# Self-attention with dynamic convolution, cross-attention and top-two mixture of experts

A Trainium2 kernel in raw Bass, and a series of changes to it. Each change is traced through the code, then its result is given.

The kernel runs self-attention, cross-attention over 1601 context rows and an expert layer one after the other, each with a hand-written program per engine. In cross-attention, `block` and its helpers build lists of steps, and every engine walks those same lists and performs its own part of each step. Operands of the projections and of the scores are split into a high part, copied by ScalarE, and a low part, subtracted by VectorE or GpSimd, and three products are summed in PSUM. `ps_s` holds the scores of two key tiles in four banks, `ps_ring` is three banks that jobs take in turn, and `pexp` has seven buffers of exponentials. Counting semaphores such as `scores_ready`, `exp_done`, `filled` and `drained` order the engines.

## The inputs

The reference program's inputs, by name, type and shape:

~~~text
x: float32 [4, 512, 256]
ctx_1024: float32 [4, 1601, 256]
L0_attn_in_proj_w: float32 [768, 256]
L0_attn_in_proj_b: float32 [768]
L0_attn_out_proj_w: float32 [256, 512]
L0_attn_out_proj_b: float32 [256]
L0_attn_dyn_w: float32 [240, 256]
L0_attn_dyn_b: float32 [240]
L0_xattn_w_q: float32 [256, 1024]
L0_xattn_w_kv: float32 [256, 2048]
L0_xattn_w_out: float32 [1024, 256]
L0_xattn_b_out: float32 [256]
L0_ffn_Wg: float32 [256, 8]
L0_ffn_W1: float32 [8, 256, 512]
L0_ffn_b1: float32 [8, 512]
L0_ffn_W2: float32 [8, 512, 256]
L0_ffn_b2: float32 [8, 256]
~~~

## The kernel

This version passes the check below. Parts that the changes do not touch are left out, as marked.

~~~python
from contextlib import ExitStack
import concourse.bass as bass
from concourse import mybir
P = 128
F32 = mybir.dt.float32
F32R = mybir.dt.float32r
U32 = mybir.dt.uint32
ALU = mybir.AluOpType
ACT = mybir.ActivationFunctionType
AX = mybir.AxisListType
B, N, E = 4, 512, 256
EC = E // P
NC = N // P
M = 1601
SH_, SD = 16, 16
TAPS, PAD_L = 15, 7
XH, XD = 16, 64
PAIRS = XH // 2
QUADS = XH // 4
MT = (M + P - 1) // P
M_LAST = M - (MT - 1) * P
CW = 402
KC0 = [0, CW, 2 * CW, M - CW]
NE, HID, TOPK = 8, 512, 2
HC = HID // P
QKV = 3 * E
DYN = SH_ * TAPS
ALLW = QKV + DYN
HALF = ALLW // 2
EPS = 1e-5
def sems(ctx, nc, names):
    return {n: ctx.enter_context(nc.semaphore(n)) for n in names.split()}
def need(eng, sem, value):
    if not isinstance(value, int) or value > 0:
        eng.wait_ge(sem, value)
def self_attention(nc, a, X, consts, loads, x1_hi, x1_lo):
    ident, ones, neghalf = consts["ident"], consts["ones"], consts["neghalf"]
    with ExitStack() as ctx:
        def sb(name, shape, dt=F32):
            return ctx.enter_context(nc.sbuf_tensor("sa_" + name, shape, dt))
# ... lines 41 to 77 left out
        ps_qkv = ctx.enter_context(nc.psum_tensor("ps_qkv", [P, 2, 2, 512], F32))
        ps_cat = ctx.enter_context(nc.psum_tensor("ps_cat", [P, 2, 512], F32))
        ps_out = ctx.enter_context(nc.psum_tensor("ps_out", [P, 512], F32))
        ps_x1 = ctx.enter_context(nc.psum_tensor("ps_x1", [P, 512], F32))
# ... lines 82 to 88 left out
        RSTD_AT = 2
# ... lines 90 to 99 left out
        def _(sp):
            sp.dma_start(wv_nat[:], a["w_v"].rearrange("(k p) n -> p k n", p=P)).then_inc(s["fold_in"], 16)
            sp.dma_start(dynT[:], a["dynT"].rearrange("(k p) n -> p k n", p=P)).then_inc(s["fold_in"], 16)
            sp.dma_start(bv_col[:], a["b_v"]).then_inc(s["fold_in"], 16)
            sp.dma_start(w_raw[:, :, 0:QKV], a["w_inT"].rearrange("(k p) n -> p k n", p=P)).then_inc(s["w_in"], 16)
            for c in range(NC):
                for k in range(EC):
                    if c >= 2 and k == 0:
                        sp.wait_ge(s["x_lo_done"], c - 1)
                    src = a["xT"].rearrange("(k p) (t c n) -> p k t c n", p=P, t=B, c=NC)[:, k, :, c, :]
                    sp.dma_start(xT[:, c % 2, k], src).then_inc(x_in[c % 2], 16)
                if c == 0:
                    sp.dma_start(bias[:, 0:QKV], a["b_in"].broadcast_to([P, QKV])).then_inc(s["b_in"], 16)
                    sp.dma_start(bias[:, QKV:ALLW], a["b_dyn"].broadcast_to([P, DYN])).then_inc(s["b_in"], 16)
                    sp.dma_start(X[:], a["x"].rearrange("(t p) e -> p t e", p=P)).then_inc(s["res_in"], 16)
                    sp.dma_start(bo[:], a["b_o"].broadcast_to([P, E])).then_inc(s["res_in"], 16)
                    sp.dma_start(xbo[:], a["b_xo"].broadcast_to([P, E])).then_inc(s["res_in"], 16)
                    sp.dma_start(wo_raw[:], a["w_oT"].rearrange("(k p) n -> p k n", p=P)).then_inc(s["wo_in"], 16)
            loads.start(sp, a)
            for n in range(NC * B):
                c, t = n // B, n % B
                sp.wait_ge(s["x1_hi_done"], n + 1)
                sp.dma_start(x1_hi[t][:, :, c * P:(c + 1) * P], x1s_hi[:, n % 2].bitcast(F32)).then_inc(x1_out[n % 2], 16)
                sp.wait_ge(s["x1_lo_done"], n + 1)
                sp.dma_start(x1_lo[t][:, :, c * P:(c + 1) * P], x1s_lo[:, n % 2].bitcast(F32)).then_inc(x1_out[n % 2], 16)
            for q in x1_out:
                sp.wait_ge(q, 16 * NC * B)
# ... lines 127 to 263 left out
        def _(act):
            def split_x(c):
                act.wait_ge(x_in[c % 2], 16 * EC * (c // 2 + 1))
                if c >= 2:
                    act.wait_ge(s["qkv_mm"], 2 * B * (c - 1))
                nc.scalar.copy(xT_hi[:, c % 2], xT[:, c % 2]).then_inc(s["x_hi_done"], 1)
            def exp_taps(c):
                act.wait_ge(s["tap_sub"], c + 1)
                nc.scalar.activation(tap[:], tap[:], ACT.Exp).then_inc(s["tap_exp"], 1)
            def exp_scores(c):
                act.wait_ge(s["score_sub"], c + 1)
                nc.scalar.activation(sc[:], sc[:], ACT.Exp, scale=SD ** -0.5).then_inc(s["score_exp"], 1)
            def high_cat(c, t):
                n = B * c + t
                act.wait_ge(s["cat_tr"], n + 1)
                need(act, s["out_mm"], n - 1)
                nc.scalar.copy(cat_hi[:, n % 2], ps_cat[:, n % 2]).then_inc(s["cat_hi_done"], 1)
            def high_x1(c, t):
                n = B * c + t
                act.wait_ge(s["x1_tr"], n + 1)
                if n >= 2:
                    act.wait_ge(x1_out[n % 2], 32 * (n // 2))
                nc.scalar.copy(x1s_hi[:, n % 2], ps_x1[:, 0:E].rearrange("p (k n) -> p k n", k=EC))\
                    .then_inc(s["x1_hi_done"], 1)
            def take(c, t):
                n = B * c + t
                if t == 0 and c >= 2:
                    act.wait_ge(s["attn_done"], c - 1)
                    act.wait_ge(s["conv_step"], 3 * B * (c - 1))
                for h in range(2):
                    act.wait_ge(s["qkv_mm"], 2 * n + h + 1)
                    nc.scalar.copy(qkv[:, c % 2, t, h * HALF:(h + 1) * HALF], ps_qkv[:, n % 2, h, 0:HALF])\
                        .then_inc(s["qkv_ready"], 1)
            act.wait_ge(s["w_in"], 16)
            nc.scalar.copy(w_hi[:, :, 0:QKV], w_raw[:, :, 0:QKV]).then_inc(s["w_hi_done"], 1)
            split_x(0)
            act.wait_ge(s["fold_evac"], 1)
            nc.scalar.copy(w_hi[:, :, QKV:ALLW], w_raw[:, :, QKV:ALLW]).then_inc(s["w_hi_done"], 1)
            act.wait_ge(s["step"], 2)
            nc.scalar.copy(sel[:], sel_raw[:])
            act.wait_ge(s["fold_evac"], 2)
            nc.scalar.copy(bias2[:], bias[:]).then_inc(s["bias_hi"], 1)
            for t in range(B):
                take(0, t)
            split_x(1)
            act.wait_ge(s["wo_in"], 16)
            nc.scalar.copy(wo_hi[:], wo_raw[:]).then_inc(s["w_hi_done"], 1)
            act.wait_ge(s["res_in"], 48)
            nc.scalar.copy(bo2[:], bo[:]).then_inc(s["bias_hi"], 1)
            steps = dict(P=(take, 1), C=(high_cat, -1), X=(high_x1, -2), T=(exp_taps, 0), E=(exp_scores, 0), S=(split_x, 2))
            run(steps, "C0 X0 C1 X1 C2 T P0 X2 E P1 C3 S X3 P2 P3")
        @block.vector
        def _(dve):
            done = [0]
            def link(ins):
                done[0] += 1
                ins.then_inc(s["step"], 1)
                dve.wait_ge(s["step"], done[0])
# ... lines 322 to 335 left out
            for part, cols in enumerate((slice(0, QKV), slice(QKV, ALLW))):
                dve.wait_ge(s["w_hi_done"], part + 1)
                nc.vector.tensor_tensor(w_lo[:, :, cols], w_raw[:, :, cols], w_hi[:, :, cols].bitcast(F32),
                                        ALU.subtract).then_inc(s["w_lo_done"], 1)
            low = slice(32, 64)
            dve.wait_ge(s["bias_hi"], 1)
# ... lines 342 to 352 left out
            def tap_maxima(c):
                dve.wait_ge(s["qkv_ready"], 2 * B * (c + 1))
                logits = qkv[:, c % 2, :, QKV:ALLW].rearrange("p t (h k) -> p t h k", k=TAPS)
                nc.vector.tensor_reduce(tmx[:], logits, AX.X, ALU.max).then_inc(s["tap_max"], 1)
            def attend(c, part):
                q, k, v = (qkv[:, c % 2, :, j * E:(j + 1) * E] for j in range(3))
# ... lines 359 to 364 left out
                elif part == 1:
# ... lines 366 to 368 left out
                    nc.vector.tensor_tensor(sc[:], sc[:], mx[:].unsqueeze(2).broadcast_to([P, B, B, SH_]),
                                            ALU.subtract).then_inc(s["score_sub"], 1)
                elif part == 2:
                    dve.wait_ge(s["tap_exp"], c + 1)
# ... lines 373 to 393 left out
            def low_cat(c, t):
                n = B * c + t
                dve.wait_ge(s["cat_hi_done"], n + 1)
                nc.vector.tensor_tensor(cat_lo[:, n % 2], ps_cat[:, n % 2], cat_hi[:, n % 2].bitcast(F32),
                                        ALU.subtract).then_inc(s["cat_lo_done"], 1)
            def residual(c, t):
                n = B * c + t
# ... lines 401 to 414 left out
            def normalise(c):
                dve.wait_ge(s["rstd_done"], c + 1)
                for t in range(B):
                    nc.vector.tensor_scalar(X[:, t * NC + c], y[:, t], mv[:, t, 0:1], rstd[:, t:t + 1],
                                            ALU.subtract, ALU.mult).then_inc(s["x1_done"], 1)
            def low_x1(c, t):
                n = B * c + t
# ... lines 422 to 424 left out
                nc.vector.tensor_tensor(x1s_lo[:, n % 2], ps_x1[:, 0:E].rearrange("p (k n) -> p k n", k=EC),
                                        x1s_hi[:, n % 2].bitcast(F32), ALU.subtract).then_inc(s["x1_lo_done"], 1)
            steps = dict(W=(split_out, 0), A=(attend, 0), M=(tap_maxima, 1), C=(low_cat, -1), R=(residual, -1),
                         V=(statistics, -1), N=(normalise, -1), X=(low_x1, -2))
            tap_maxima(0)
            run(steps, "A0 X0 C0 C1 A1 A2 X1 R0 C2 A3 W X2 R1 C3 X3 R2 A4 R3 V A5 M N")
RING = 3
RING_JOBS = ("K", "Q", "MX", "SH", "V", "RS", "OP")
NPB = 7
MX_BEFORE = (0, 0, 1, 0, 0, 0, 0, 0, 0, 0, 1, 0, 1)
MX_BEHIND = (1, 1, 1, 1, 1, 1, 1, 1, 1, 1, 1, 1, 1)
def pexp_buffer(t):
    return NPB - 1 if t == MT - 1 else t % (NPB - 1)
def maxima_of(p):
    return [[("MX", p, c, h, q) for h in range(2)] for c in range(4) for q in range(NC)]
def first_keys(p):
    return [("K", p, 0), ("Q", p), ("K", p, 1)]
# ... lines 442 to 452 left out
def block(p, more, maxima, tail):
    steps = []
    def some(k):
        for _ in range(k):
            if maxima:
                steps.extend(maxima.pop(0))
    for t in range(MT):
        some(MX_BEFORE[t])
        steps.append(("S", p, t))
        some(MX_BEHIND[t])
        before, behind = more.get(t, ((), ()))
        steps.extend(before)
        if t % 2 == 1 and t >= 3:
            steps += [("PV", p, t - 3), ("PV", p, t - 2)]
        steps.extend(behind)
    some(len(maxima))
    steps += [("PV", p, t) for t in range(MT - 3, MT)]
    return steps + tail
def chain(p, back):
    return {3: ([("RS", p)], []), 4: ([], [("R1", p, 0)]), 5: ([], [("R1", p, 1)]), 6: ([], [("R1", p, 2)]),
            7: ([], [("R1", p, 3), ("R2", p)]), 8: ([], [("R3", p), ("R4", p)]),
            9: ([], [("OP", p, 0, back), ("OP", p, 1, back)])}
def join(*parts):
    out = {}
    for part in parts:
# ... lines 478 to 480 left out
    return out
def one_round(first=False, batch_ends=False, last=False):
    own = {1: ([], [("K", 1, 2), ("K", 1, 3)])}
    loads = {0: ([], ([] if last else [("LDB",)]) + [("LDA",)]), 10: ([], [("WA",)])}
# ... lines 485 to 496 left out
class Count:
    def __init__(self, before, steps, prev):
        self.before, self.here, self.prev, self.jobs, self.njobs = before, {}, prev, {}, 0
        self.prologue = not prev
# ... lines 501 to 514 left out
    def start(self):
        self.njobs = 0
    def of(self, key):
        return self.before.get(key, 0) + self.here.get(key, 0)
    def slot(self):
        return self.njobs % RING
    def job(self, st):
        if st in self.jobs:
            slot, n = self.jobs[st]
            return slot, self.before.get("ring%d" % slot, 0) + n
        slot, n = self.prev[st]
        return slot, self.before.get("ring%d" % slot, 0) + n
# ... lines 527 to 531 left out
    def left(self):
        return {st: (slot, n - self.total["ring%d" % slot]) for st, (slot, n) in self.jobs.items()}
def walk(eng, handle):
    def run(i, steps, before, prev):
        n = Count(before, steps, prev)
        n.start()
# ... lines 538 to 545 left out
    per_inner, per_ending = Count({}, inner, left).total, Count({}, ending, left).total
    def before(inners, endings):
        return {k: opening.total.get(k, 0) + zero.total.get(k, 0) + inners * per_inner.get(k, 0)
                + endings * per_ending.get(k, 0) for k in set(per_ending) | set(opening.total)}
# ... lines 550 to 557 left out
WA_W = EC * (P + P + 2 * P) + 2 * E
WB_W = EC * 2 * P
class FirstLoads:
    def __init__(self, nc, ctx):
        self.ctx_raw, self.wa_raw, self.wb_raw = (
            ctx.enter_context(nc.sbuf_tensor(n, shape, F32))
# ... lines 564 to 570 left out
def cross_attention(nc, a, X, consts, loads, x1_hi, x1_lo):
    ctx_raw, wa_raw, wb_raw = loads.ctx_raw, loads.wa_raw, loads.wb_raw
    ident, ones = consts["ident"], consts["ones"]
    with ExitStack() as ctx:
        def sb(name, shape, dt=F32):
            return ctx.enter_context(nc.sbuf_tensor("xa_" + name, shape, dt))
# ... lines 577 to 594 left out
        ps_s = ctx.enter_context(nc.psum_tensor("ps_s", [P, 2, 2, N], F32))
        ps_pv = ctx.enter_context(nc.psum_tensor("ps_pv", [P, N], F32))
        ps_ring = ctx.enter_context(nc.psum_tensor("ps_ring", [P, RING, 512], F32))
# ... lines 598 to 612 left out
        def w_out(t, p):
            at = EC * 4 * P + p * E
            return t[:, at:at + E]
        def rows(t):
            return M_LAST if t == MT - 1 else P
        def half(p64):
            return slice(0, XD) if p64 == 0 else slice(XD, P)
        def user_before(p, t):
            return p * MT + t - (MT if t == MT - 1 else NPB if t < NPB - 1 else NPB - 1)
        def adds_through(m):
            return m // MT * (MT - 1) + max(m % MT, 1)
        def next_batch(i):
            return (i + 1) // QUADS
        def pack_at(i):
            return i % QUADS
        @block.sync
        def _(sp):
            def handle(i, n, st):
                kind = st[0]
                if n.prologue and kind in ("LDC", "LDA", "LDB"):
                    return
                if kind == "LDC":
                    need(sp, s["ctx_lo_done"], n.of("CX"))
                    sp.dma_start(ctx_raw[:], a["ctxT"][bass.ds(next_batch(i), 1)]
                                 .rearrange("b (k p) m -> p (b k) m", p=P)).then_inc(s["ctx_in"], 16)
                elif kind == "LDA":
                    need(sp, s["wa_lo_done"], n.of("WA"))
                    sp.dma_start(wa_raw[:], a["pack_a"][bass.ds(pack_at(i), 1)].rearrange("b p w -> p (b w)"))\
                        .then_inc(s["wa_in"], 16)
                elif kind == "LDB":
                    need(sp, s["wb_lo_done"], n.of("WB"))
                    sp.dma_start(wb_raw[:], a["pack_b"][bass.ds(pack_at(i), 1)].rearrange("b p w -> p (b w)"))\
                        .then_inc(s["wb_in"], 16)
                elif kind == "X1":
                    if not n.prologue:
                        slot, c = n.job(("K", 1, 3))
                        sp.wait_ge(filled[slot], c)
                    for dst, src in ((xh, x1_hi), (xl, x1_lo)):
                        sp.dma_start(dst[:].bitcast(F32), src[bass.ds(next_batch(i), 1)]
                                     .rearrange("b p k n -> p (b k) n")).then_inc(s["x1_in"], 16)
            walk(sp, handle)
        @block.tensor
        def _(pe):
# ... lines 656 to 659 left out
            def project(out, terms):
                for q, (w, x) in enumerate(terms):
                    ins = nc.tensor.matmul(out, w, x, start=q == 0, stop=q == len(terms) - 1)
                return ins
            def handle(i, n, st):
                kind = st[0]
                if kind == "S":
                    p, t = st[1:]
                    if t == 0:
                        r, c = n.job(("SH", p))
                        pe.wait_ge(drained[r], c)
                    need(pe, s["exp_done"], n.of("S") - 1)
                    m, ms = rows(t), slice(t * P, t * P + rows(t))
                    for q, (kk, qq) in enumerate(((k_hi[p][:, ms], q_hi[p]), (k_lo[p][:, ms], q_hi[p]),
                                                  (k_hi[p][:, ms], q_lo[p]), (row_one[:, 0:m], q_neg[p]))):
                        for h in range(2):
                            ins = nc.tensor.matmul(ps_s[0:m, t_of(n), h, :], kk[half(h)], qq[half(h), :],
                                                   start=q == 0, stop=q == 3)
                    ins.then_inc(s["scores_ready"], 1)
                elif kind == "PV":
                    p, t = st[1:]
                    if t == 0:
                        need(pe, s["pv_copied"], n.of("COPY"))
                        if p == 0:
                            r, c = n.job(("V", MT - 1))
                            pe.wait_ge(drained[r], c)
                    pe.wait_ge(s["exp_done"], n.of("PV") + 1)
                    m, buf = rows(t), pexp_buffer(t)
                    for h in range(2):
                        at = (2 * p + h) * XD
                        ins = nc.tensor.matmul(ps_pv[half(h), :], v[0:m, t, at:at + XD], pexp[0:m, buf, h, :],
                                               start=t == 0, stop=t == MT - 1)
                    ins.then_inc(s["pv_done"], 1)
                elif kind == "K":
                    p, c = st[1:]
# ... lines 695 to 702 left out
                    terms = [(w_kq(wh, p, 0, k), (ctx_hi if ch else ctx_lo)[:, k, cols])
                             for wh, ch in ((1, 1), (0, 1), (1, 0)) for k in range(EC)]
                    project(ps_ring[:, r, 0:CW], terms).then_inc(filled[r], 1)
                elif kind == "Q":
                    p = st[1]
                    r = take_bank(n)
                    pe.wait_ge(s["x1_in"], 32 * n.of("X1"))
                    terms = [(w_kq(wh, p, 1, k), (xh if ch else xl)[:, k, :])
                             for wh, ch in ((1, 1), (0, 1), (1, 0)) for k in range(EC)]
                    project(ps_ring[:, r, :], terms).then_inc(filled[r], 1)
                elif kind == "MX":
                    p, c, h, q = st[1:]
# ... lines 715 to 720 left out
                    nc.tensor.matmul(ps_ring[:, r, 0:CW], q_hi[p][half(h), q * P:(q + 1) * P],
                                     k_hi[p][half(h), KC0[c]:KC0[c] + CW], start=True, stop=True)\
                        .then_inc(filled[r], 1)
                elif kind == "SH":
                    r = take_bank(n)
                    pe.wait_ge(s["shift_ready"], 2 * (n.of("SH") + 1))
                    for q in range(NC):
                        ins = nc.tensor.matmul(ps_ring[:, r, q * P:(q + 1) * P], negmax[:, q, :], ident[:],
                                               start=True, stop=True)
                    ins.then_inc(filled[r], 1)
                elif kind == "V":
                    t = st[1]
                    r = take_bank(n)
                    m, ms = rows(t), slice(t * P, t * P + rows(t))
                    terms = [((ctx_hi if ch else ctx_lo)[:, k, ms], w_a(wa_hi if wh else wa_lo, 2, k))
                             for wh, ch in ((1, 1), (0, 1), (1, 0)) for k in range(EC)]
                    project(ps_ring[0:m, r, 0:4 * XD], terms).then_inc(filled[r], 1)
                elif kind == "RS":
                    p = st[1]
                    r = take_bank(n)
                    pe.wait_ge(s["add_done"], n.of("ADD"))
                    for h in range(2):
                        ins = nc.tensor.matmul(ps_ring[half(h), r, :], ones[:, 0:XD], total[p][:, h, :],
                                               start=True, stop=True)
                    ins.then_inc(filled[r], 1)
                elif kind == "OP":
                    p, j = st[1:3]
                    r = take_bank(n)
                    pe.wait_ge(s["att_ready"], n.of("R4"))
                    for q in range(2):
                        cs = slice((2 * j + q) * P, (2 * j + q + 1) * P)
                        terms = [(att_hi[:, cs], w_out(wa_hi, p)), (att_lo[:, cs], w_out(wa_hi, p)),
                                 (att_hi[:, cs], w_out(wa_lo, p))]
                        ins = project(ps_ring[:, r, q * E:(q + 1) * E], terms)
                    ins.then_inc(filled[r], 1)
            def t_of(n):
                return n.here.get("S", 0) % 2
            pe.wait_ge(s["ones_set"], 1)
            walk(pe, handle)
        @block.scalar
        def _(act):
            def handle(i, n, st):
                kind = st[0]
                if kind == "S":
                    p, t = st[1:]
                    act.wait_ge(s["scores_ready"], n.of("S") + 1)
                    m, buf, prev = rows(t), pexp_buffer(t), user_before(p, t)
                    first = n.before.get("S", 0)
                    need(act, s["pv_done"], first + prev + 1)
                    need(act, s["add_done"], n.before.get("ADD", 0) + adds_through(prev))
                    nc.scalar.activation(pexp[0:m, buf], ps_s[0:m, (p * MT + t) % 2], ACT.Exp, scale=XD ** -0.5)\
                        .then_inc(s["exp_done"], 1)
                elif kind == "PV" and st[2] == MT - 1:
                    act.wait_ge(s["pv_done"], n.of("PV") + 1)
                    need(act, s["att_done"], n.of("R2"))
                    nc.scalar.copy(pv_sb[:], ps_pv[:]).then_inc(s["pv_copied"], 1)
                elif kind == "K":
                    p, c = st[1:]
                    r = n.slot()
                    act.wait_ge(filled[r], n.of("ring%d" % r) + 1)
                    skip = 3 * CW - KC0[3] if c == 3 else 0
                    nc.scalar.copy(k_hi[p][:, KC0[c] + skip:KC0[c] + CW], ps_ring[:, r, skip:CW])\
                        .then_inc(s["k_hi_done"], 1)
                elif kind == "Q":
                    p = st[1]
                    r = n.slot()
                    act.wait_ge(filled[r], n.of("ring%d" % r) + 1)
                    nc.scalar.copy(q_hi[p][:], ps_ring[:, r, :]).then_inc(s["q_hi_done"], 1)
                elif kind == "RS":
                    r = n.slot()
                    act.wait_ge(filled[r], n.of("ring%d" % r) + 1)
                    need(act, s["inv_ready"], n.of("R1"))
                    nc.scalar.copy(sums[:], ps_ring[:, r, :]).then_inc(drained[r], 1)
                elif kind == "R3":
                    act.wait_ge(s["att_done"], n.of("R3") + 1)
                    nc.scalar.copy(att_hi[:], att[:]).then_inc(s["att_hi_done"], 1)
                elif kind == "SH":
                    p = st[1]
                    r = n.slot()
                    act.wait_ge(filled[r], n.of("ring%d" % r) + 1)
                    nc.scalar.copy(q_neg[p][:], ps_ring[:, r, :]).then_inc(drained[r], 1)
                elif kind == "V":
                    t = st[1]
                    r = n.slot()
                    act.wait_ge(filled[r], n.of("ring%d" % r) + 1)
                    nc.scalar.copy(v[0:rows(t), t, :], ps_ring[0:rows(t), r, 0:4 * XD]).then_inc(drained[r], 1)
                elif kind == "CX":
                    k = st[1]
                    act.wait_ge(s["ctx_in"], 16 * n.of("LDC"))
                    if k == 0 and not n.prologue:
                        r, c = n.job(("K", 1, 3))
                        act.wait_ge(filled[r], c)
                    nc.scalar.copy(ctx_hi[:, k], ctx_raw[:, k]).then_inc(s["ctx_hi_done"], 1)
                elif kind == "WA":
                    act.wait_ge(s["wa_in"], 16 * n.of("LDA"))
                    nc.scalar.copy(wa_hi[:], wa_raw[:]).then_inc(s["wa_hi_done"], 1)
                elif kind == "WB":
                    act.wait_ge(s["wb_in"], 16 * n.of("LDB"))
                    nc.scalar.copy(wb_hi[:], wb_raw[:]).then_inc(s["wb_hi_done"], 1)
            walk(act, handle)
        def add(pool, n, st):
            p, t = st[1:]
            m, buf, b0 = rows(t), pexp_buffer(t), pexp_buffer(0)
            pool.wait_ge(s["exp_done"], n.of("PV") + 1)
            need(pool, s["add_done"], n.of("ADD"))
            first = pexp[0:m, b0] if t == 1 else total[p][0:m]
            nc.gpsimd.tensor_tensor(total[p][0:m], first, pexp[0:m, buf], ALU.add).then_inc(s["add_done"], 1)
        @block.gpsimd
        def _(pool):
            def handle(i, n, st):
                kind = st[0]
                if kind == "PV" and st[2] >= 1:
                    add(pool, n, st)
                elif kind == "CX" and st[1] == 0:
                    k = st[1]
                    pool.wait_ge(s["ctx_hi_done"], n.of("CX") + 1)
                    nc.gpsimd.tensor_tensor(ctx_lo[:, k], ctx_raw[:, k], ctx_hi[:, k].bitcast(F32), ALU.subtract)\
                        .then_inc(s["ctx_lo_done"], 1)
                elif kind == "WA":
                    pool.wait_ge(s["wa_hi_done"], n.of("WA") + 1)
                    nc.gpsimd.tensor_tensor(wa_lo[:], wa_raw[:], wa_hi[:].bitcast(F32), ALU.subtract)\
                        .then_inc(s["wa_lo_done"], 1)
                elif kind == "WB":
                    pool.wait_ge(s["wb_hi_done"], n.of("WB") + 1)
                    nc.gpsimd.tensor_tensor(wb_lo[:], wb_raw[:], wb_hi[:].bitcast(F32), ALU.subtract)\
                        .then_inc(s["wb_lo_done"], 1)
            walk(pool, handle)
        @block.vector
        def _(dve):
            nc.vector.memset(negmax[:], 0.0)
            nc.vector.memset(att[:], 0.0).then_inc(s["zero_set"], 1)
            dve.wait_ge(s["zero_set"], 1)
            for h in range(2):
                nc.vector.memset(att[h * XD:h * XD + 1, 0:P], 1.0).then_inc(s["zero_set"], 1)
            dve.wait_ge(s["zero_set"], 3)
            nc.vector.tensor_copy(row_one[:], att[:, 0:P]).then_inc(s["ones_set"], 1)
            def handle(i, n, st):
                kind = st[0]
                if kind == "CX" and st[1] == 1:
                    dve.wait_ge(s["ctx_hi_done"], n.of("CX") + 1)
                    nc.vector.tensor_tensor(ctx_lo[:, 1], ctx_raw[:, 1], ctx_hi[:, 1].bitcast(F32), ALU.subtract)\
                        .then_inc(s["ctx_lo_done"], 1)
                elif kind == "K":
# ... lines 864 to 868 left out
                    nc.vector.tensor_tensor(k_lo[p][:, cols], ps_ring[:, r, skip:CW],
                                            k_hi[p][:, cols].bitcast(F32), ALU.subtract).then_inc(drained[r], 1)
                elif kind == "Q":
                    p = st[1]
# ... lines 873 to 876 left out
                elif kind == "MX":
                    p, c, h, q = st[1:]
                    r = n.slot()
                    dve.wait_ge(filled[r], n.of("ring%d" % r) + 1)
                    nc.vector.tensor_reduce(parts[:, h, q, c:c + 1], ps_ring[:, r, 0:CW], AX.X, ALU.max)\
                        .then_inc(drained[r], 1)
                elif kind == "SH":
                    p = st[1]
                    r, c = n.job(("MX", p, 3, 1, NC - 1))
                    dve.wait_ge(drained[r], c)
                    for h, col in ((0, 0), (1, XD)):
                        nc.vector.tensor_reduce(negmax[:, :, col:col + 1], parts[:, h], AX.X, ALU.max, negate=True)\
                            .then_inc(s["shift_ready"], 1)
                elif kind == "R1":
                    if st[2] == 0:
                        r, c = n.job(("RS", st[1]))
                        dve.wait_ge(drained[r], c)
                        need(dve, s["att_done"], n.of("R2"))
                    cs = slice(st[2] * N // 4, (st[2] + 1) * N // 4)
                    nc.vector.reciprocal(inv[:, cs], sums[:, cs]).then_inc(s["inv_ready"], 1)
                elif kind == "R2":
                    dve.wait_ge(s["inv_ready"], n.of("R1"))
                    dve.wait_ge(s["pv_copied"], n.of("R2") + 1)
                    need(dve, s["att_ready"], n.of("R4"))
                    nc.vector.tensor_tensor(att[:], pv_sb[:], inv[:], ALU.mult).then_inc(s["att_done"], 1)
                elif kind == "R4":
                    dve.wait_ge(s["att_hi_done"], n.of("R4") + 1)
                    nc.vector.tensor_tensor(att_lo[:], att[:], att_hi[:].bitcast(F32), ALU.subtract)\
                        .then_inc(s["att_ready"], 1)
                elif kind == "OP":
                    p, j, back = st[1:]
                    r = n.slot()
                    dve.wait_ge(filled[r], n.of("ring%d" % r) + 1)
                    xs = X[:, bass.ds((i - back) // QUADS * NC + 2 * j, 2), :].rearrange("p t e -> p (t e)")
                    nc.vector.tensor_tensor(xs, ps_ring[:, r, :], xs, ALU.add).then_inc(drained[r], 1)
            walk(dve, handle)
ASG = TOPK * B * NC
NBK = B * N * TOPK // P + NE - 1
YROWS = TOPK * B * N + NBK * P
def experts(nc, a, X, consts, out):
    ident, ones, neghalf = consts["ident"], consts["ones"], consts["neghalf"]
    T = B * NC
    BF16 = mybir.dt.bfloat16
    x2 = nc.dram_tensor("x2", [B * N, E], F32, kind="Internal").ap()
    ybuf = nc.dram_tensor("ybuf", [YROWS, E], F32, kind="Internal").ap()
    with ExitStack() as ctx:
        def sb(name, shape, dt=F32):
            return ctx.enter_context(nc.sbuf_tensor("ex_" + name, shape, dt))
        WW = EC * HID + HC * E
# ... lines 926 to 929 left out
        LO = 32
# ... lines 931 to 968 left out
        sel = sb("sel", [P, 2, P], F32R)
        with ExitStack() as short:
            w_raw = [short.enter_context(nc.sbuf_tensor(f"ex_w_raw{p}", [P, WW + HC], F32)) for p in range(2)]
        h_hi, h_lo = sb("h_hi", [P, 2, HID], F32R), sb("h_lo", [P, 2, HID], F32R)
        h_f, y_sb = sb("h_f", [P, 2, HID]), sb("y_sb", [P, 3, E])
        back = w_hi[:, 0:4, :].bitcast(F32).rearrange("p a (b e) -> p (a b) e", e=E)
        ps_x = ctx.enter_context(nc.psum_tensor("ps_x", [P, 2, 512], F32))
        ps_h = ctx.enter_context(nc.psum_tensor("ps_h", [P, 2, HID], F32))
        ps_t = ctx.enter_context(nc.psum_tensor("ps_t", [P, 2, HID], F32))
        ps_y = ctx.enter_context(nc.psum_tensor("ps_y", [P, 2, 512], F32))
        s = sems(ctx, nc, "const_in w_in0 w_in1 w_hi_done w_lo_done var_ready rstd_half rstd_ready x_done x2_out xT_tr "
                          "xT_done gate_mm gate_sub gate_exp zero_set b1_tr b_hi_done b_ready consts_done mask_ready rank_mm "
                          "digits_ready one_q_done one_r_done val_done table_mm list_ready step "
                          "g_in0 g_in1 g_in2 s_out0 s_out1 s_out2 xb_tr xb_hi_done xb_done sel_done "
                          "h_mm h_copied h_tr h_hi_done h_done y_mm y_copied back_in0 back_in1 back_in2 back_in3 first_added "
                          "fvar frstd_half frstd fdone stored")
        w_in = [s["w_in0"], s["w_in1"]]
# ... lines 986 to 993 left out
        def _(sp):
            sp.dma_start(wg[:], a["Wg"].rearrange("(k p) e -> p k e", p=P)).then_inc(s["const_in"], 16)
            sp.dma_start(b2_raw[:], a["b2"]).then_inc(s["const_in"], 16)
            for p in range(2):
                sp.dma_start(w_raw[p][:], pack[p]).then_inc(w_in[p], 16)
            for b in range(B):
                sp.wait_ge(s["x_done"], NC * (b + 1))
                sp.dma_start(x2.rearrange("(t p) e -> p t e", p=P)[:, tiles(b), :], X[:, tiles(b), :])\
                    .then_inc(s["x2_out"], 16)
            for e in range(2, NE):
                sp.wait_ge(s["w_lo_done"], e - 1)
                sp.dma_start(w_raw[e % 2][:], pack[e]).then_inc(w_in[e % 2], 16)
            for r in range(3):
                sp.wait_ge(s_out[r], 16 * ((NBK - r + 2) // 3))
            for b in range(B):
                for j in range(TOPK):
                    src = ybuf[j * B * N + b * N:j * B * N + (b + 1) * N].rearrange("(t p) e -> p t e", p=P)
                    sp.dma_start(back[:, j * T + NC * b:j * T + NC * (b + 1), :], src).then_inc(back_in[b], 16)
            for b in range(B):
                sp.wait_ge(s["fdone"], NC * (b + 1))
                sp.dma_start(out[b].rearrange("(t p) e -> p t e", p=P), X[:, tiles(b), :]).then_inc(s["stored"], 16)
            sp.wait_ge(s["stored"], 16 * B)
# ... lines 1016 to 1070 left out
        @block.tensor
        def _(pe):
            pe.wait_ge(s["const_in"], 32)
            def gate(t):
                pe.wait_ge(s["xT_done"], t + 1)
                for k in range(EC):
                    ins = nc.tensor.matmul(ps_t[:, 0, t * NE:(t + 1) * NE], xT_f[:, t % 2, k], wg[:, k],
                                           start=k == 0, stop=k == EC - 1)
                ins.then_inc(s["gate_mm"], 1)
            for t in range(T):
                pe.wait_ge(s["x_done"], t + 1)
                need(pe, s["xT_done"], t - 1)
                for k in range(EC):
# ... lines 1084 to 1157 left out
        def _(act):
            act.wait_ge(s["zero_set"], 1)
            nc.scalar.copy(bx[:], zero[:, 0:1].broadcast_to([P, HID + E]))
            act.wait_ge(s["const_in"], 32)
            def take_weights(e):
                act.wait_ge(w_in[e % 2], 16 * (e // 2 + 1))
                nc.scalar.copy(b1c[:, e], w_raw[e % 2][:, WW:WW + HC])
                nc.scalar.copy(w_hi[:, e], w_raw[e % 2][:, 0:WW]).then_inc(s["w_hi_done"], 1)
            take_weights(0)
            take_weights(1)
            for t in range(T):
                act.wait_ge(s["xT_tr"], t + 1)
                need(act, s["gate_mm"], t - 1)
                nc.scalar.copy(xT_f[:, t % 2].rearrange("p k n -> p (k n)"), ps_x[:, t % 2, 0:E]).then_inc(s["xT_done"], 1)
            act.wait_ge(s["gate_sub"], 1)
            nc.scalar.activation(probs[:], probs[:], ACT.Exp).then_inc(s["gate_exp"], 1)
            for e in range(2, NE):
                take_weights(e)
            nc.scalar.copy(bx[0:NE, HID:HID + E], b2_raw[:]).then_inc(s["b_hi_done"], 1)
            act.wait_ge(s["b1_tr"], 1)
            nc.scalar.copy(bx[0:NE, 0:HID], ps_y[0:NE, 1, :]).then_inc(s["b_hi_done"], 1)
            def take_x(q):
                act.wait_ge(s["xb_tr"], q + 1)
                need(act, s["h_mm"], q - 1)
                nc.scalar.copy(xb_hi[:, q % 2], ps_x[:, q % 2, 0:E]).then_inc(s["xb_hi_done"], 1)
                need(act, s["y_mm"], q - 1)
                nc.scalar.copy(sel[:, q % 2], pick[:, q:q + 1].bitcast(F32).broadcast_to([P, P])).then_inc(s["sel_done"], 1)
            def take_h(q):
                act.wait_ge(s["h_mm"], q + 1)
                need(act, s["h_tr"], q - 1)
                nc.scalar.copy(h_f[:, q % 2], ps_h[:, q % 2]).then_inc(s["h_copied"], 1)
            def high_h(q):
                act.wait_ge(s["h_tr"], q + 1)
                need(act, s["y_mm"], q - 1)
                nc.scalar.activation(h_hi[:, q % 2], ps_t[:, q % 2], ACT.Relu).then_inc(s["h_hi_done"], 1)
            act.wait_ge(s["list_ready"], 1)
            take_x(0)
            for q in range(NBK):
                take_h(q)
                if q + 1 < NBK:
                    take_x(q + 1)
                high_h(q)
        @block.vector
        def _(dve):
            done = [0]
            def link(ins):
                done[0] += 1
                ins.then_inc(s["step"], 1)
                dve.wait_ge(s["step"], done[0])
            nc.vector.memset(zero[:], 0.0).then_inc(s["zero_set"], 1)
            def statistics(t0, sem):
                for t in range(t0, t0 + NC):
# ... lines 1210 to 1214 left out
            def normalise(t0, sem):
                for t in range(t0, t0 + NC):
                    nc.vector.tensor_scalar(X[:, t], X[:, t], mv[:, t, 0:1], rstd[:, t:t + 1],
                                            ALU.subtract, ALU.mult).then_inc(sem, 1)
            def over_experts(x):
                return x.unsqueeze(2).broadcast_to([P, T, NE])
            for b in range(B):
                statistics(NC * b, s["var_ready"])
            for b in range(B):
                dve.wait_ge(s["rstd_ready"], b + 1)
                normalise(NC * b, s["x_done"])
            dve.wait_ge(s["gate_mm"], T)
            logits = ps_t[:, 0, 0:T * NE].rearrange("p (t e) -> p t e", e=NE)
            link(nc.vector.tensor_reduce(gred[:], logits, AX.X, ALU.max))
            nc.vector.tensor_tensor(probs[:], logits, over_experts(gred[:]), ALU.subtract).then_inc(s["gate_sub"], 1)
            dve.wait_ge(s["gate_exp"], 1)
            link(nc.vector.tensor_reduce(gred[:], probs[:], AX.X, ALU.add))
            link(nc.vector.reciprocal(gred[:], gred[:]))
            link(nc.vector.tensor_tensor(probs[:], probs[:], over_experts(gred[:]), ALU.mult))
# ... lines 1234 to 1274 left out
            ROUND = 12582912.0
# ... lines 1276 to 1279 left out
            link(nc.vector.tensor_tensor(one_q[:], iota[:, 0:NBK].unsqueeze(1).broadcast_to([P, ASG, NBK]),
                                         quo[:].unsqueeze(2).broadcast_to([P, ASG, NBK]), ALU.is_equal))
            nc.vector.tensor_scalar(val_q[:, :, 0], one_q[:], col[:], None, ALU.mult).then_inc(s["val_done"], 1)
            nc.vector.tensor_tensor(val_q[:, :, 1], one_q[:], iota_a[:].unsqueeze(2).broadcast_to([P, ASG, NBK]), ALU.mult)\
                .then_inc(s["val_done"], 1)
# ... lines 1285 to 1304 left out
            nc.vector.tensor_copy(sidx[:], pad[:])
            nc.vector.tensor_scalar(gidx[:], wrap[:], 0.0, None, ALU.max).then_inc(s["list_ready"], 1)
            dve.wait_ge(s["b_hi_done"], 2)
            nc.vector.tensor_tensor(bx[LO:LO + NE, 0:HID], ps_y[0:NE, 1, :], bx[0:NE, 0:HID].bitcast(F32),
                                    ALU.subtract).then_inc(s["b_ready"], 1)
            nc.vector.tensor_tensor(bx[LO:LO + NE, HID:HID + E], b2_raw[:], bx[0:NE, HID:HID + E].bitcast(F32),
                                    ALU.subtract).then_inc(s["b_ready"], 1)
            def take_x(q):
                dve.wait_ge(s["xb_hi_done"], q + 1)
                need(dve, s["h_mm"], q - 1)
                nc.vector.tensor_tensor(xb_lo[:, q % 2], ps_x[:, q % 2, 0:E], xb_hi[:, q % 2].bitcast(F32), ALU.subtract)\
                    .then_inc(s["xb_done"], 1)
            def low_h(q):
                dve.wait_ge(s["h_hi_done"], q + 1)
                need(dve, s["y_mm"], q - 1)
                nc.vector.scalar_tensor_tensor(out=h_lo[:, q % 2], in0=ps_t[:, q % 2], scalar=0.0,
                                               in1=h_hi[:, q % 2].bitcast(F32), op0=ALU.max, op1=ALU.subtract)\
                    .then_inc(s["h_done"], 1)
# ... lines 1323 to 1348 left out
def build(nc, a, out):
    with ExitStack() as ctx:
        X = ctx.enter_context(nc.sbuf_tensor("X", [P, B * NC, E], F32))
        consts = {n: ctx.enter_context(nc.sbuf_tensor(n, [P, P], F32)) for n in ("ident", "ones", "neghalf")}
        x1_hi = nc.dram_tensor("x1_hi", [B, P, EC, N], F32, kind="Internal").ap()
        x1_lo = nc.dram_tensor("x1_lo", [B, P, EC, N], F32, kind="Internal").ap()
# ... lines 1355 to 1359 left out
def layout(i):
# ... lines 1361 to 1364 left out
    def cols(w, quad, pair=None):
        lo = quad * 4 * XD if pair is None else (quad * 2 + pair) * 2 * XD
        w = w[:, lo:lo + (4 if pair is None else 2) * XD]
        return w.reshape(EC, P, -1).transpose(1, 0, 2).reshape(P, -1)
    def rows(quad, pair):
        return o[(quad * 2 + pair) * P:(quad * 2 + pair + 1) * P]
    nxt = [(j + 1) % QUADS for j in range(QUADS)]
# ... lines 1372 to 1388 left out
def kernel(**inputs):
# ... lines 1390 to 1394 left out
    for name, v in layout(inputs).items():
        v = np.ascontiguousarray(v)
        arrays["in_" + name] = v
        a[name] = nc.dram_tensor("in_" + name, v.shape, mybir.dt.from_np(v.dtype), kind="ExternalInput").ap()
    out = nc.dram_tensor("out", (B, N, E), F32, kind="ExternalOutput").ap()
# ... lines 1400 to 1403 left out
~~~

## The check

Each version is built for the chip and then run in the instruction-level simulator with its race detector on. The run must end, and the outputs must be finite and agree with the reference within bounds. A version can fail by a data race (a PSUM bank conflict among them), a semaphore race, a deadlock, NaN or inf, wrong values, a read of memory that it has not written, or a refusal by the build. The simulator fills memory that was never written with NaN and refuses most reads of bytes that still belong to an earlier tile.

## Change 1, to the kernel above

~~~diff
--- before.py
+++ after.py
@@ -431,8 +431,8 @@
 RING = 3
 RING_JOBS = ("K", "Q", "MX", "SH", "V", "RS", "OP")
 NPB = 7
-MX_BEFORE = (0, 0, 1, 0, 0, 0, 0, 0, 0, 0, 1, 0, 1)
-MX_BEHIND = (1, 1, 1, 1, 1, 1, 1, 1, 1, 1, 1, 1, 1)
+MX_BEFORE = (0, 0, 0, 0, 1, 0, 0, 1, 0, 0, 1, 0, 1)
+MX_BEHIND = (0, 1, 1, 1, 1, 1, 1, 1, 1, 1, 1, 1, 1)
 def pexp_buffer(t):
     return NPB - 1 if t == MT - 1 else t % (NPB - 1)
 def maxima_of(p):
@@ -812,6 +812,9 @@
                         act.wait_ge(filled[r], c)
                     nc.scalar.copy(ctx_hi[:, k], ctx_raw[:, k]).then_inc(s["ctx_hi_done"], 1)
                 elif kind == "WA":
+                    if ("OP", 1, 1, 1) in n.jobs:
+                        r, c = n.job(("OP", 1, 1, 1))
+                        act.wait_ge(filled[r], c)
                     act.wait_ge(s["wa_in"], 16 * n.of("LDA"))
                     nc.scalar.copy(wa_hi[:], wa_raw[:]).then_inc(s["wa_hi_done"], 1)
                 elif kind == "WB":
~~~

The change moves some "MX" pairs to later places in `block` and makes ScalarE wait on `filled` for the second "OP" job before it rewrites `wa_hi`. Two things are to be checked: whether each "MX" still follows the keys it reads and precedes the "SH" that needs it, and whether the awaited `filled` count is one that TensorE reaches without waiting on that ScalarE copy.

`maxima_of` yields 16 entries, four per key chunk, and `block` pops them in order. The number popped by the end of tiles 0 to 7 was 1, 2, 4, 5, 6, 7, 8, 9 and becomes 0, 1, 2, 3, 5, 6, 7, 9. From the entry behind tile 7 on, the tables agree, and both total 16. No "MX" moves ahead of a step that it followed. Chunk 2 begins with the ninth entry, behind tile 7, while `own` puts `("K", 1, 2)` and `("K", 1, 3)` behind tile 1. The last pair stays behind tile 12, so "SH" finds the same maxima before it. All engines take `n.slot()` from the same list, so their banks agree.

`chain` puts both "OP" jobs behind tile 9, and `loads` puts "WA" behind tile 10. After `take_bank`, "OP" waits for `att_ready`, which VectorE raises in "R4" after ScalarE's "R3", both behind tile 8. These steps precede "WA" in ScalarE's own walk, so TensorE fills that bank without the `wa_hi` copy. A list without the job skips the wait.

Verdict: it passes the check.

Result: the version passed the check.

## Change 2, on top of change 1

~~~diff
--- before.py
+++ after.py
@@ -459,6 +459,8 @@
     for t in range(MT):
         some(MX_BEFORE[t])
         steps.append(("S", p, t))
+        if t % 2 == 1 or t == MT - 1:
+            steps.append(("SX", p, t - t % 2))
         some(MX_BEHIND[t])
         before, behind = more.get(t, ((), ()))
         steps.extend(before)
@@ -617,6 +619,10 @@
             return M_LAST if t == MT - 1 else P
         def half(p64):
             return slice(0, XD) if p64 == 0 else slice(XD, P)
+        def buf_of(p, t):
+            return (p * MT + t) % 2
+        def shifted_with(t):
+            return (t,) if t == MT - 1 else (t, t + 1)
         def user_before(p, t):
             return p * MT + t - (MT if t == MT - 1 else NPB if t < NPB - 1 else NPB - 1)
         def adds_through(m):
@@ -665,17 +671,24 @@
                 kind = st[0]
                 if kind == "S":
                     p, t = st[1:]
+                    need(pe, s["exp_done"], n.of("S") - 1)
+                    m, ms = rows(t), slice(t * P, t * P + rows(t))
+                    for q, (kk, qq) in enumerate(((k_hi[p][:, ms], q_hi[p]), (k_lo[p][:, ms], q_hi[p]),
+                                                  (k_hi[p][:, ms], q_lo[p]))):
+                        for h in range(2):
+                            nc.tensor.matmul(ps_s[0:m, buf_of(p, t), h, :], kk[half(h)], qq[half(h), :],
+                                             start=q == 0, stop=False)
+                elif kind == "SX":
+                    p, t = st[1:]
                     if t == 0:
                         r, c = n.job(("SH", p))
                         pe.wait_ge(drained[r], c)
-                    need(pe, s["exp_done"], n.of("S") - 1)
-                    m, ms = rows(t), slice(t * P, t * P + rows(t))
-                    for q, (kk, qq) in enumerate(((k_hi[p][:, ms], q_hi[p]), (k_lo[p][:, ms], q_hi[p]),
-                                                  (k_hi[p][:, ms], q_lo[p]), (row_one[:, 0:m], q_neg[p]))):
-                        for h in range(2):
-                            ins = nc.tensor.matmul(ps_s[0:m, t_of(n), h, :], kk[half(h)], qq[half(h), :],
-                                                   start=q == 0, stop=q == 3)
-                    ins.then_inc(s["scores_ready"], 1)
+                    both = shifted_with(t)
+                    for g, (u, h) in enumerate((u, h) for u in both for h in range(2)):
+                        at, m = slice(32 * g, 32 * g + 32), rows(u)
+                        ins = nc.tensor.matmul(ps_s[0:m, buf_of(p, u), h, :], row_one[at, 0:m], q_neg[p][at, :],
+                                               start=False, stop=True)
+                    ins.then_inc(s["scores_ready"], len(both))
                 elif kind == "PV":
                     p, t = st[1:]
                     if t == 0:
@@ -753,8 +766,6 @@
                                  (att_hi[:, cs], w_out(wa_lo, p))]
                         ins = project(ps_ring[:, r, q * E:(q + 1) * E], terms)
                     ins.then_inc(filled[r], 1)
-            def t_of(n):
-                return n.here.get("S", 0) % 2
             pe.wait_ge(s["ones_set"], 1)
             walk(pe, handle)
         @block.scalar
@@ -853,9 +864,9 @@
             nc.vector.memset(negmax[:], 0.0)
             nc.vector.memset(att[:], 0.0).then_inc(s["zero_set"], 1)
             dve.wait_ge(s["zero_set"], 1)
-            for h in range(2):
-                nc.vector.memset(att[h * XD:h * XD + 1, 0:P], 1.0).then_inc(s["zero_set"], 1)
-            dve.wait_ge(s["zero_set"], 3)
+            for g in range(4):
+                nc.vector.memset(att[32 * g:32 * g + 1, 0:P], 1.0).then_inc(s["zero_set"], 1)
+            dve.wait_ge(s["zero_set"], 5)
             nc.vector.tensor_copy(row_one[:], att[:, 0:P]).then_inc(s["ones_set"], 1)
             def handle(i, n, st):
                 kind = st[0]
@@ -887,8 +898,9 @@
                     p = st[1]
                     r, c = n.job(("MX", p, 3, 1, NC - 1))
                     dve.wait_ge(drained[r], c)
-                    for h, col in ((0, 0), (1, XD)):
-                        nc.vector.tensor_reduce(negmax[:, :, col:col + 1], parts[:, h], AX.X, ALU.max, negate=True)\
+                    for h in range(2):
+                        nc.vector.tensor_reduce(negmax[:, :, 32 * h::XD].rearrange("p q g -> p g q"),
+                                                parts[:, h].unsqueeze(1).broadcast_to([P, 2, NC, 4]), AX.X, ALU.max, negate=True)\
                             .then_inc(s["shift_ready"], 1)
                 elif kind == "R1":
                     if st[2] == 0:
~~~

The change takes the shift matmul out of "S" into an "SX" step per pair of tiles, with four 32-row slices of `row_one` and `q_neg`. Two things are to be checked: whether ScalarE, still waiting on `scores_ready` at each "S", blocks nothing TensorE needs before the raising "SX", and whether `negmax` and `row_one` give every slice its own head's shift.

"SX" follows the "S" of tiles 1, 3, up to 11, and of tile 12. At an even "S" ScalarE stops until the next tile's "SX" raises `scores_ready` by 2; for tile 12, "SX" comes at once. In between, TensorE has "MX" pairs, which VectorE drains, and the next "S", which needs exponentials that ScalarE issued before it stopped. On even tiles the printed lines of `chain` and `loads` place "R1", "R3", "R4", "LDA", "LDB" and "WA", none with a TensorE part. "RS", "OP", every "PV" in the tile loop and the "K" of `own` stand on odd tiles, behind "SX". VectorE stops in "R4" behind tile 8, but that tile's "MX" pair precedes it. By the steps printed, TensorE therefore reaches "SX".

Slices 0 to 3 serve (t, 0), (t, 1), (t+1, 0), (t+1, 1) from rows 0, 32, 64, 96. `row_one` has a one at each, after 1 + 4 = 5 counts of `zero_set`. The reduction for `h` writes columns 32h and 32h + 64 of `negmax`, so head 0 is at 0 and 64 and head 1 at 32 and 96. Each slice adds its own head's shift to a bank that "S" started. "S" at tile 0 no longer waits for "SH", but it no longer reads `q_neg` either, and TensorE's own "SH" step before it still waits for `shift_ready`, which VectorE raises after its "K" and "Q" steps.

Verdict: it passes the check.

Result: the version passed the check.

## Change 3, on top of change 1

~~~diff
--- before.py
+++ after.py
@@ -812,9 +812,6 @@
                         act.wait_ge(filled[r], c)
                     nc.scalar.copy(ctx_hi[:, k], ctx_raw[:, k]).then_inc(s["ctx_hi_done"], 1)
                 elif kind == "WA":
-                    if ("OP", 1, 1, 1) in n.jobs:
-                        r, c = n.job(("OP", 1, 1, 1))
-                        act.wait_ge(filled[r], c)
                     act.wait_ge(s["wa_in"], 16 * n.of("LDA"))
                     nc.scalar.copy(wa_hi[:], wa_raw[:]).then_inc(s["wa_hi_done"], 1)
                 elif kind == "WB":
@@ -975,10 +972,11 @@
         h_hi, h_lo = sb("h_hi", [P, 2, HID], F32R), sb("h_lo", [P, 2, HID], F32R)
         h_f, y_sb = sb("h_f", [P, 2, HID]), sb("y_sb", [P, 3, E])
         back = w_hi[:, 0:4, :].bitcast(F32).rearrange("p a (b e) -> p (a b) e", e=E)
-        ps_x = ctx.enter_context(nc.psum_tensor("ps_x", [P, 2, 512], F32))
+        ps_x = ctx.enter_context(nc.psum_tensor("ps_x", [P, 2, E], F32))
         ps_h = ctx.enter_context(nc.psum_tensor("ps_h", [P, 2, HID], F32))
         ps_t = ctx.enter_context(nc.psum_tensor("ps_t", [P, 2, HID], F32))
         ps_y = ctx.enter_context(nc.psum_tensor("ps_y", [P, 2, 512], F32))
+        ps_g = ctx.enter_context(nc.psum_tensor("ps_g", [P, 512], F32))
         s = sems(ctx, nc, "const_in w_in0 w_in1 w_hi_done w_lo_done var_ready rstd_half rstd_ready x_done x2_out xT_tr "
                           "xT_done gate_mm gate_sub gate_exp zero_set b1_tr b_hi_done b_ready consts_done mask_ready rank_mm "
                           "digits_ready one_q_done one_r_done val_done table_mm list_ready step "
@@ -1077,7 +1075,7 @@
             def gate(t):
                 pe.wait_ge(s["xT_done"], t + 1)
                 for k in range(EC):
-                    ins = nc.tensor.matmul(ps_t[:, 0, t * NE:(t + 1) * NE], xT_f[:, t % 2, k], wg[:, k],
+                    ins = nc.tensor.matmul(ps_g[:, t * NE:(t + 1) * NE], xT_f[:, t % 2, k], wg[:, k],
                                            start=k == 0, stop=k == EC - 1)
                 ins.then_inc(s["gate_mm"], 1)
             for t in range(T):
@@ -1171,7 +1169,7 @@
             for t in range(T):
                 act.wait_ge(s["xT_tr"], t + 1)
                 need(act, s["gate_mm"], t - 1)
-                nc.scalar.copy(xT_f[:, t % 2].rearrange("p k n -> p (k n)"), ps_x[:, t % 2, 0:E]).then_inc(s["xT_done"], 1)
+                nc.scalar.copy(xT_f[:, t % 2].rearrange("p k n -> p (k n)"), ps_x[:, t % 2]).then_inc(s["xT_done"], 1)
             act.wait_ge(s["gate_sub"], 1)
             nc.scalar.activation(probs[:], probs[:], ACT.Exp).then_inc(s["gate_exp"], 1)
             for e in range(2, NE):
@@ -1182,7 +1180,7 @@
             def take_x(q):
                 act.wait_ge(s["xb_tr"], q + 1)
                 need(act, s["h_mm"], q - 1)
-                nc.scalar.copy(xb_hi[:, q % 2], ps_x[:, q % 2, 0:E]).then_inc(s["xb_hi_done"], 1)
+                nc.scalar.copy(xb_hi[:, q % 2], ps_x[:, q % 2]).then_inc(s["xb_hi_done"], 1)
                 need(act, s["y_mm"], q - 1)
                 nc.scalar.copy(sel[:, q % 2], pick[:, q:q + 1].bitcast(F32).broadcast_to([P, P])).then_inc(s["sel_done"], 1)
             def take_h(q):
@@ -1227,7 +1225,7 @@
                 dve.wait_ge(s["rstd_ready"], b + 1)
                 normalise(NC * b, s["x_done"])
             dve.wait_ge(s["gate_mm"], T)
-            logits = ps_t[:, 0, 0:T * NE].rearrange("p (t e) -> p t e", e=NE)
+            logits = ps_g[:, 0:T * NE].rearrange("p (t e) -> p t e", e=NE)
             link(nc.vector.tensor_reduce(gred[:], logits, AX.X, ALU.max))
             nc.vector.tensor_tensor(probs[:], logits, over_experts(gred[:]), ALU.subtract).then_inc(s["gate_sub"], 1)
             dve.wait_ge(s["gate_exp"], 1)
@@ -1315,7 +1313,7 @@
             def take_x(q):
                 dve.wait_ge(s["xb_hi_done"], q + 1)
                 need(dve, s["h_mm"], q - 1)
-                nc.vector.tensor_tensor(xb_lo[:, q % 2], ps_x[:, q % 2, 0:E], xb_hi[:, q % 2].bitcast(F32), ALU.subtract)\
+                nc.vector.tensor_tensor(xb_lo[:, q % 2], ps_x[:, q % 2], xb_hi[:, q % 2].bitcast(F32), ALU.subtract)\
                     .then_inc(s["xb_done"], 1)
             def low_h(q):
                 dve.wait_ge(s["h_hi_done"], q + 1)
~~~

The change drops the ScalarE wait on `filled` before the `wa_hi` copy, packs both halves of `ps_x` into 2 KiB per partition, and gives the gate logits their own `ps_g`. Two things are to be checked: whether the "OP" matmuls have finished reading `wa_hi` when ScalarE rewrites it, and whether TensorE never writes one half of `ps_x` while another engine reads the other.

ScalarE's "WA" copy stands behind tile 10, after its own "S" of tile 10. That "S" waits for a `scores_ready` count that TensorE raises after the "OP" matmuls behind tile 9, and matmuls complete in program order. The copy into `wa_hi` finds those reads finished even without the dropped wait.

`ps_x` as `[P, 2, E]` takes 2 * 256 * 4 = 2048 bytes per partition, so both halves share one bank in all four quadrants. With `ps_g` the banks number 1 + 2 + 2 + 2 + 1 = 8, which fits. For tile 0 ScalarE waits for `xT_tr` at 1 and then reads `ps_x[:, t % 2]`, half 0. TensorE, ahead of tile 1, has `x_done` at 2 and `need(pe, s["xT_done"], t - 1)`, which asks for 0 and emits no wait.

TensorE can thus write half 1 while ScalarE reads half 0, and no semaphore orders them. The distance of two protects bytes, not a bank. The Trainium skill's page "PSUM — Partial Sum Buffer" states that two engines in one bank and quadrant collide even on disjoint columns; on the chip the read can return wrong data.

Verdict: it fails with a data race.

Result: the version failed with a data race.

~~~text
PsumBankConflict: PSUM bank conflict (core 0): Activation READ(ps_x) and the earlier PE WRITE(ps_x) both use PSUM bank 0, partitions 0-31, and nothing orders them: the earlier instruction is PE instruction #8506 and engine Activation is only synchronized with PE instructions through #8504. Two engines may not access one 2048-byte PSUM bank within the same 32-partition quadrant at the same time, reads included and whether or not their bytes overlap (here partitions 0-127 on PE and 0-127 on Activation): the bank is one single-ported RAM per partition and the hardware does not arbitrate. On trn2 the NEFF runs to completion and NRT reports TRAINIUM_NC_ERROR_TYPE_PSUM_COLLISION (NRT_EXEC_COMPLETED_WITH_ERR, code 1004), a colliding read can return corrupted data and a colliding Activation or DVE write is mostly dropped; measured for every pairing of a PE write, an Activation read or write and a DVE read or write in one block, clean across quadrants and across banks. Order the two with a semaphore wait, or put them on different banks. (neuron-cc's scheduler fences such pairs, in a pass concourse does not run; Tile serializes the accesses to each PSUM bank.)
[cut]
~~~

## Change 4, on top of change 2

~~~diff
--- before.py
+++ after.py
@@ -772,15 +772,16 @@
         def _(act):
             def handle(i, n, st):
                 kind = st[0]
-                if kind == "S":
-                    p, t = st[1:]
-                    act.wait_ge(s["scores_ready"], n.of("S") + 1)
-                    m, buf, prev = rows(t), pexp_buffer(t), user_before(p, t)
+                if kind == "SX":
+                    p = st[1]
+                    act.wait_ge(s["scores_ready"], n.of("S"))
                     first = n.before.get("S", 0)
-                    need(act, s["pv_done"], first + prev + 1)
-                    need(act, s["add_done"], n.before.get("ADD", 0) + adds_through(prev))
-                    nc.scalar.activation(pexp[0:m, buf], ps_s[0:m, (p * MT + t) % 2], ACT.Exp, scale=XD ** -0.5)\
-                        .then_inc(s["exp_done"], 1)
+                    for t in shifted_with(st[2]):
+                        m, buf, prev = rows(t), pexp_buffer(t), user_before(p, t)
+                        need(act, s["pv_done"], first + prev + 1)
+                        need(act, s["add_done"], n.before.get("ADD", 0) + adds_through(prev))
+                        nc.scalar.activation(pexp[0:m, buf], ps_s[0:m, buf_of(p, t)], ACT.Exp, scale=XD ** -0.5)\
+                            .then_inc(s["exp_done"], 1)
                 elif kind == "PV" and st[2] == MT - 1:
                     act.wait_ge(s["pv_done"], n.of("PV") + 1)
                     need(act, s["att_done"], n.of("R2"))
@@ -864,9 +865,9 @@
             nc.vector.memset(negmax[:], 0.0)
             nc.vector.memset(att[:], 0.0).then_inc(s["zero_set"], 1)
             dve.wait_ge(s["zero_set"], 1)
-            for g in range(4):
-                nc.vector.memset(att[32 * g:32 * g + 1, 0:P], 1.0).then_inc(s["zero_set"], 1)
-            dve.wait_ge(s["zero_set"], 5)
+            for h in range(2):
+                nc.vector.memset(att[h * XD:h * XD + 1, 0:P], 1.0).then_inc(s["zero_set"], 1)
+            dve.wait_ge(s["zero_set"], 3)
             nc.vector.tensor_copy(row_one[:], att[:, 0:P]).then_inc(s["ones_set"], 1)
             def handle(i, n, st):
                 kind = st[0]
~~~

The change moves the ScalarE exponentials to the "SX" step and sets ones in two rows of `att`, at multiples of `XD`, before the copy to `row_one`. Two things are to be checked: whether each 32-row slice `at` of `row_one` holds the one that its `q_neg` row must meet, and whether `scores_ready` stands at `n.of("S")` when both tiles' scores are complete.

`zero_set` reaches 1 + 2 = 3, and `row_one` has ones at rows 0 and 64 only. The slices start at rows 0, 32, 64, 96 and serve (t, 0), (t, 1), (t+1, 0), (t+1, 1). `negmax` holds head 0 in columns 0 and 64, so head 0 gets its own maximum in every tile, tile 12 included. Slices 1 and 3 of `row_one` are all zero, so head 1 gets no shift in any tile. A shift that is the same for all keys of a query cancels: `pv_sb` and `sums` are built from the same `pexp`, and "R2" takes their quotient. What head 1 loses is range: with `scale=XD ** -0.5`, or 1/8, an fp32 exponential overflows only for a raw score above about 700, and a sum of 1601 of them can overflow from about 650, that is, 64 products averaging about 10. The inputs are not printed, but the queries come from normalised rows, so scores of that size are not to be expected.

TensorE raises `scores_ready` by `len(both)`, 2 per pair and 1 for tile 12, on the last shift matmul. Both "S" steps are counted before "SX", so `n.of("S")` reads 2, 4, up to 12, then 13, the same totals. ScalarE's exponentials read finished scores, and the softmax keeps its value.

Verdict: it passes the check.

Result: the version passed the check.
